# A change to a kernel

A Trainium2 kernel in raw Bass. Each change is traced through the code before it is run; then its result is given, and at the end why.

## The inputs

From the reference program:

~~~python
kernel_name = 'mk_macaron_d1_jaxref_r8_874bb7'
~~~

The reference program's inputs, by name, type and shape:

~~~text
L0_attn_x: float32 [4, 512, 128]
L0_attn_attn_W: float32 [128, 256]
L0_attn_attn_b: float32 [256]
L0_attn_freq_W: float32 [256, 64]
L0_attn_freq_b: float32 [64]
L0_attn_out_W: float32 [128, 128]
L0_attn_out_b: float32 [128]
L0_attn_proj_W: float32 [128, 128]
L0_attn_proj_b: float32 [128]
L0_attn_identity: float32 [128]
L0_ffn_norm_weight: float32 [128]
L0_ffn_router_w: float32 [8, 128]
L0_ffn_router_b: float32 [8]
L0_ffn_fc1_w: float32 [8, 512, 128]
L0_ffn_fc1_b: float32 [8, 512]
L0_ffn_fc2_w: float32 [8, 128, 512]
L0_ffn_fc2_b: float32 [8, 128]
~~~

## The kernel

This version passes the check below. Parts that the changes do not touch are left out, as marked.

~~~python
from contextlib import ExitStack
import numpy as np
import concourse.bass as bass
from concourse import mybir
BATCHES, SEQ, C = 4, 512, 128
P = 128
TOKENS = BATCHES * SEQ
TILES = TOKENS // P
TPB = SEQ // P
EXPERTS, FF = 8, 512
CAP = TOKENS // EXPERTS
FT = FF // P
CT = CAP // P
NF = 64
STEPS = (SEQ - 1).bit_length()
PAD = SEQ // 2
# ... lines 17 to 22 stand in the diff
SHIFTS = [26, 22, 18, 14, 10, 6, 2, 0]
SEGS = P // EXPERTS
# ... lines 25 to 28 left out
I32 = mybir.dt.int32
U32 = mybir.dt.uint32
# ... lines 31 to 37 stand in the diff
    f = np.zeros((P, CF_WIDTH), np.float32)
    at = {k: slice(o, o + w) for k, (o, w) in CF.items()}
# ... lines 40 to 42 left out
    f[:, at["below"]] = (e[:, None] == e[None]) & (g[:, None] < g[None])
    f[:, at["same"]] = e[:, None] == e[None]
# ... lines 45 to 54 stand in the diff
        i[:, DIGITS + d] = s
    i[:, DIGITS - 1] = np.where(g < 4, g, 0x40000000)
    return f, i
class Chain:
    def __init__(self, eng, sem):
        self.eng, self.sem, self.n, self.base = eng, sem, 0, 0
    def mark(self, ins):
        ins.then_inc(self.sem, 1)
        self.n += 1
    def wait(self):
        self.eng.wait_ge(self.sem, self.base + self.n)
    def link(self, ins):
        self.mark(ins)
        self.wait()
def build(nc, x, attn_w, attn_b, freq_w, freq_b, out_w, out_b, proj_w, proj_b, identity,
          norm_w, router_wt, router_b, blob, fc2_b, const_f, const_i, out):
    ctx = ExitStack()
    with ctx:
        def sb(name, shape, dt=F32):
            return ctx.enter_context(nc.sbuf_tensor(name, shape, dt))
        def sem(name):
            return ctx.enter_context(nc.semaphore(name))
        rows_dram = [nc.dram_tensor(f"rows{k}", [TOKENS, ROW], F32, kind="Internal").ap() for k in range(2)]
        acc_dram = [nc.dram_tensor(f"acc{k}", [TOKENS, C], F32, kind="Internal").ap() for k in range(2)]
        cf = sb("cf", [P, CF_WIDTH])
        ci = sb("ci", [P, 2 * DIGITS], I32)
        def const(name):
            o, w = CF[name]
            return cf[:, o:o + w]
        ident = const("ident")
        xres = sb("xres", [P, TILES, C])
        normed = sb("normed", [P, TILES, ROW])
        stats = sb("stats", [P, TILES, 6])
# ... lines 88 to 93 stand in the diff
        normed_t = sb("normed_t", [P, 2, SEQ])
        logits = sb("logits", [P, TILES, EXPERTS])
# ... lines 96 to 99 left out
        prob_et = sb("prob_et", [P, EXPERTS, TILES])
        prob_wide = sb("prob_wide", [P, TILES, EXPERTS, SEGS])
        prefix = sb("prefix", [P, 1], I32)
        cand = sb("cand", [P, 1], I32)
        digit = sb("digit", [P, 1], I32)
        passing = sb("passing", [P, 1])
        enough = sb("enough", [P, 1], BF16)
        compared = sb("compared", [P, TOKENS], BF16)
        prob_t = sb("prob_t", [P, P])
        above = sb("above", [P, P])
        equal = sb("equal", [P, P])
        equal_rank = sb("equal_rank", [P, P])
# ... lines 112 to 124 stand in the diff
        token_in = sb("token_in", [P, EXPERTS * CT])
        token_f = sb("token_f", [P, EXPERTS * CT])
        token_i = sb("token_i", [P, EXPERTS * CT], I32)
        gate_sum = sb("gate_sum", [P, TILES])
        gate_cap = sb("gate_cap", [P, TILES])
# ... lines 130 to 141 stand in the diff
        attn_b_sb = sb("attn_b_sb", [P, 2])
        freq_in = sb("freq_in", [P, 2, NF])
        freq_sb = sb("freq_sb", [P, 2, 2, NF])
        out_w_sb = sb("out_w_sb", [P, C])
        proj_w_sb = sb("proj_w_sb", [P, C])
        ident_col = sb("ident_col", [P, 1])
        rows3 = sb("rows3", [3, 3, C])
        rest3 = sb("rest3", [3, 2, 3 * C])
        parts3 = sb("parts3", [3, 3, 3 * C], BF16)
        pick3 = sb("pick3", [3, 2, 3 * C])
        bias3 = sb("bias3", [3, 3, C], BF16)
# ... lines 153 to 160 left out
        z_rec = sb("z_rec", [P, 2, TPB])
        gated = sb("gated", [P, 2, SEQ])
# ... lines 163 to 184 stand in the diff
        a_qv = sem("a_qv")
        a_f = sem("a_f")
        a_turns = sem("a_turns")
        a_frac = sem("a_frac")
        a_waves = sem("a_waves")
# ... lines 190 to 194 left out
        a_proj = sem("a_proj")
        a_res = sem("a_res")
        block = ctx.enter_context(nc.Block())
        x_tiles = x.rearrange("b (t p) c -> p (b t) c", p=P)
        out_tiles = out.rearrange("b (t p) c -> p (b t) c", p=P)
# ... lines 200 to 206 stand in the diff
            sp.dma_start(router_sb[:, :], router_wt).then_inc(s_const, 16)
            sp.dma_start(router_bias[:, :], router_b.rearrange("(a e) -> a e", a=1).to_broadcast([P, EXPERTS]))\
              .then_inc(s_const, 16)
            sp.dma_start(attn_w_sb[:, :], attn_w).then_inc(s_wts, 16)
            sp.dma_start(attn_b_sb[:, :], attn_b).then_inc(s_wts, 16)
# ... lines 212 to 221 left out
            def load_expert(f, e, par):
                sp.dma_start(weights[:, par, :], blob_e[bass.ds(e, 1), :, :].rearrange("a p n -> (a p) n"))\
                  .then_inc(f[f"weights{par}"], 16)
                sp.dma_start(fc2_bias[:, par, :], fc2_b[bass.ds(e, 1), :].to_broadcast([P, C]))\
                  .then_inc(f[f"weights{par}"], 16)
            for k in range(2):
                f = ffn[k]
                if k:
                    sp.wait_ge(ffn[0]["y"], EXPERTS)
                for par in range(2):
# ... lines 232 to 265 stand in the diff
                for c in range(CT):
# ... lines 267 to 293 stand in the diff
                    act.wait_ge(f["norm_ps"], b + 1)
                    if b >= 2:
# ... lines 296 to 301 stand in the diff
                for b in range(BATCHES):
                    tiles = slice(b * TPB, (b + 1) * TPB)
                    nc.scalar.activation(
                        prob_wide[:, tiles, :, :],
                        normed[:, tiles, C:ROW].rearrange("p t (e a) -> p t e a", a=1)
# ... lines 307 to 328 stand in the diff
                nc.scalar.activation(v[:, b, :], bank[3][:, :], ACT.Identity,
                                     bias=attn_b_sb[:, 1:2]).then_inc(a_qv, 1)
            def copy_q(b, u):
                act.wait_ge(a_qt, u + 1)
                nc.scalar.activation(q[:, b, PAD:PAD + SEQ], bank[b % 2][:, :], ACT.Copy).then_inc(a_q, 1)
# ... lines 334 to 357 left out
            ffn_act(1)
        @block.vector
# ... lines 360 to 396 stand in the diff
                    router_bias[:, :].rearrange("p (a e) -> p a e", a=1).to_broadcast([P, TILES, EXPERTS]), ALU.add))
                link(nc.vector.tensor_reduce(tok_max[:, :], logits[:, :, :], X, ALU.max))
                nc.vector.tensor_tensor(logits[:, :, :], logits[:, :, :], over_tiles(tok_max[:, :]),
                                        ALU.subtract).then_inc(f["centred"], 1)
# ... lines 401 to 403 left out
                nc.vector.tensor_tensor(normed[:, :, C:ROW], expd[:, :, :], over_tiles(tok_rec[:, :]),
                                        ALU.mult).then_inc(f["prob"], 1)
                nc.vector.tensor_tensor(
                    prob_et[:, :, :], expd[:, :, :].rearrange("p t e -> p e t"),
                    tok_rec[:, :].rearrange("p (a t) -> p a t", a=1).to_broadcast([P, EXPERTS, TILES]),
# ... lines 409 to 429 stand in the diff
                                                   accum_out=tile_cnt[:, 0:1]))
                nc.vector.tensor_scalar(equal[:, :], prob_t[:, :], thr, None, ALU.is_equal, ALU.add,
                                        accum_out=tile_cnt[:, 1:2]).then_inc(f["cnt"], 1)
                dve.wait_ge(f["cnt"], 1)
# ... lines 434 to 440 left out
                nc.vector.scalar_tensor_tensor(picked[:, :], picked_eq[:, :], 1.0, above[:, :], ALU.mult, ALU.add,
                                               accum_out=tile_cnt[:, 2:3]).then_inc(f["pcnt"], 1)
                dve.wait_ge(f["pcnt"], 1)
# ... lines 444 to 539 stand in the diff
                    dve.wait_ge(a_waves, u - 1)
                nc.vector.scalar_tensor_tensor(frac[:, b % 2, :], turns[:, b % 2, :], -ROUND, quad[:, b % 2, :],
                                               ALU.add, ALU.subtract).then_inc(a_frac, 1)
# ... lines 543 to 564 left out
                    unit_norm((b - 1) % BATCHES, u - 1)
            assert chain.n == n0 + per
# ... lines 567 to 585 stand in the diff
                for t in range(TPB):
                    ins = nc.tensor.transpose(bank[b % 2][:, t * P:(t + 1) * P], normed[:, b * TPB + t, 0:C], ident)
                ins.then_inc(ready, 1)
            def ffn_pe(k):
                f = ffn[k]
                def logit_tiles(b):
                    pe.wait_ge(f["norm_t"], b + 1)
                    for t in range(TPB):
                        g = b * TPB + t
                        ins = nc.tensor.matmul(bank[2][:, g * EXPERTS:(g + 1) * EXPERTS],
                                               normed_t[:, b % 2, t * P:(t + 1) * P], router_sb[:, :],
                                               start=True, stop=True)
# ... lines 598 to 603 stand in the diff
                logit_tiles(BATCHES - 1)
                pe.wait_ge(f["prob_et"], 1)
                nc.tensor.transpose(bank[0][:, 0:P], prob_et[:, :, :].rearrange("p e t -> p (e t)"), ident)\
                    .then_inc(f["prob_ps"], 1)
                for b in range(BATCHES):
                    pe.wait_ge(f["wide"], b + 1)
                    for t in range(TPB):
# ... lines 611 to 617 stand in the diff
                pe.wait_ge(f["cnt"], 1)
                nc.tensor.matmul(bank[1][:, 8:9], const("same"), tile_cnt[:, 0:1], start=True, stop=True)
                nc.tensor.matmul(bank[1][:, 9:10], const("below"), tile_cnt[:, 1:2], start=True, stop=True)\
                    .then_inc(f["cnt_ps"], 1)
                pe.wait_ge(f["pcnt"], 1)
                nc.tensor.matmul(bank[1][:, 16:17], const("below"), tile_cnt[:, 2:3], start=True, stop=True)\
                    .then_inc(f["pcnt_ps"], 1)
# ... lines 625 to 685 stand in the diff
                    pe.wait_ge(a_qv, b)
                for h in range(2):
                    ins = nc.tensor.matmul(bank[2 + h][:, :], attn_w_sb[:, h * C:(h + 1) * C], normed_t[:, b % 2, :],
# ... lines 689 to 717 left out
            def back(b, u, first=False):
                pe.wait_ge(a_qtok, u + 1)
                if not first:
                    pe.wait_ge(a_q, u - 1)
# ... lines 722 to 728 stand in the diff
                    scanned(u - 1, u - 1, first=u < 3)
# ... lines 730 to 762 left out
        fc1_b.reshape(EXPERTS, FT, P).transpose(0, 2, 1)], axis=2).reshape(EXPERTS * P, BLOB)
# ... lines 764 to 777 left out
~~~

## The check

Each version is built for the chip and then run in the instruction-level simulator with its race detector on. The run must end, and the outputs must be finite and agree with the reference within bounds. A version can fail by a data race, a semaphore race, a deadlock, NaN or inf, wrong values, a read of memory that it has not written, or a refusal by the build. The simulator fills memory that was never written with NaN and refuses most reads of bytes that still belong to an earlier tile.

## Change 1, to the kernel above

~~~diff
--- before.py
+++ after.py
@@ -17,6 +17,7 @@
 ROW = C + EXPERTS
 BLOB = FF + FT * C + FT
 LN_EPS, RMS_EPS, MM_EPS, GATE_EPS = 1e-5, 1e-5, 1e-6, 1e-9
+PER_TURN = float(1.0 / (2.0 * np.pi))
 ROUND = 1.5 * 2.0**23
 TWO_PI = 6.283185
 DIGITS = 8
@@ -31,7 +32,7 @@
 X = mybir.AxisListType.X
 CF = {}
 for _name, _width in (("ident", P), ("below", P), ("same", P), ("tile_of", TILES), ("slot", CAP), ("part", CT),
-                      ("parity", 2), ("third", 3), ("quarter", P), ("base", 1)):
+                      ("half", CT), ("parity", 2), ("third", 3), ("quarter", P), ("base", 2)):
     CF[_name] = (sum(w for _, w in CF.values()), _width)
 CF_WIDTH = sum(w for _, w in CF.values())
 def constant_tables():
@@ -45,10 +46,11 @@
     f[:, at["tile_of"]] = g[:, None] == np.arange(TILES)[None]
     f[:, at["slot"]] = np.arange(CAP)[None]
     f[:, at["part"]] = p[:, None] + P * np.arange(CT)[None]
+    f[:, at["half"]] = f[:, at["part"]] + 0.5
     f[:, at["parity"]] = (e % 2)[:, None] == np.arange(2)[None]
     f[:, at["third"]] = p[:, None] == np.arange(3)[None]
     f[:, at["quarter"]] = (np.arange(P) >= NF)[None] * 0.25
-    f[:, at["base"]] = (g * P)[:, None]
+    f[:, at["base"]] = (g * P)[:, None] * f[:, at["parity"]]
     i = np.zeros((P, 2 * DIGITS), np.int32)
     for d, s in enumerate(SHIFTS):
         i[:, d] = g << s
@@ -88,6 +90,7 @@
         mv = sb("mv", [P, TILES, 2])
         newton = sb("newton", [P, 3, TILES])
         newton_b = sb("newton_b", [P, TILES])
+        shift_by = sb("shift_by", [P, TILES])
         norm_col = sb("norm_col", [P, 1])
         router_sb = sb("router_sb", [P, EXPERTS])
         router_bias = sb("router_bias", [P, EXPERTS])
@@ -112,13 +115,12 @@
         picked_eq = sb("picked_eq", [P, P])
         picked = sb("picked", [P, P])
         rank = sb("rank", [P, P])
-        ranks_bf = sb("ranks_bf", [P, P], BF16)
+        ranks_bf = sb("ranks_bf", [P, 2, P], BF16)
         tile_cnt = sb("tile_cnt", [P, 3])
         allowed = sb("allowed", [P, 1])
         picked_end = sb("picked_end", [P, 1])
-        first_slot = sb("first_slot", [P, 1])
-        own = sb("own", [P, 2, CAP])
-        owner = sb("owner", [P, 2, CAP], BF16)
+        own = sb("own", [P, CAP])
+        owner = sb("owner", [P, CAP], BF16)
         gates_t = sb("gates_t", [P, P])
         same_bf = sb("same_bf", [P, P], BF16)
         before = sb("before", [P, EXPERTS * CT, P], BF16)
@@ -130,12 +132,11 @@
         gate_rec = sb("gate_rec", [P, TILES])
         weights = sb("weights", [P, 2, BLOB])
         fc2_bias = sb("fc2_bias", [P, 2, C])
-        taken = sb("taken", [P, 2, CT, ROW])
-        slot_gate = sb("slot_gate", [P, EXPERTS, CT])
+        taken = sb("taken", [P, EXPERTS, CT, ROW])
         taken_t = sb("taken_t", [P, 2, CAP])
         hidden = sb("hidden", [P, 2, FT, CAP])
         y_sum = sb("y_sum", [P, 2, CT, C])
-        y_gated = sb("y_gated", [P, 2, CT, C])
+        y_gated = sb("y_gated", [P, 4, CT, C])
         acc_sb = sb("acc_sb", [P, TILES, C])
         zeros = sb("zeros", [P, TPB * C])
         attn_w_sb = sb("attn_w_sb", [P, 2 * C])
@@ -163,22 +164,27 @@
         quad = ctx.enter_context(nc.psum_tensor("quad", [P, 4, SEQ], F32))
         bank = [ctx.enter_context(nc.psum_tensor(f"bank{i}", [P, SEQ], F32)) for i in range(4)]
         s_const = sem("s_const")
-        s_x = sem("s_x")
+        s_x = [sem(f"s_x{b}") for b in range(BATCHES)]
         s_wts = sem("s_wts")
         s_zeros = sem("s_zeros")
         s_setup = sem("s_setup")
+        s_attn_setup = sem("s_attn_setup")
         s_out = sem("s_out")
         s_dve = sem("s_dve")
         ffn = []
         for k in range(2):
             f = {}
-            for n in ("normed", "norm_ps", "norm_t", "logit", "centred", "exp", "prob", "cand_ps", "prob_t",
-                      "enough", "digit_ps", "cnt", "cnt_ps", "pcnt", "pcnt_ps", "owner", "rank_ps", "token",
-                      "gates", "gsum_ps", "gsum", "rows", "take_ps", "take_t", "hid_ps", "hid", "y_ps", "y", "acc",
-                      "back", "done", "prob_et", "prob_ps", "wide", "weights0", "weights1", "taken0", "taken1", "ranked"):
+            for n in ("normed", "normed_act", "shift", "norm_ps", "norm_t", "logit", "centred", "exp", "prob",
+                      "prob_et", "prob_ps", "prob_t", "wide", "cand_ps", "enough", "digit_ps", "cnt", "cnt_ps",
+                      "pcnt", "pcnt_ps", "owner", "rank_ps", "token_act", "token", "gates", "gsum_ps", "rows",
+                      "take_ps", "take_t", "hid_ps", "hid", "y_ps", "y", "acc", "res",
+                      "weights0", "weights1", *(f"taken{e}" for e in range(EXPERTS)),
+                      *(f"back{b}" for b in range(BATCHES))):
                 f[n] = sem(f"s{k}_{n}")
             ffn.append(f)
+        a_shift = sem("a_shift")
         a_normed = sem("a_normed")
+        a_normed_act = sem("a_normed_act")
         a_norm_ps = sem("a_norm_ps")
         a_norm_t = sem("a_norm_t")
         a_qv_ps = sem("a_qv_ps")
@@ -200,7 +206,9 @@
         blob_e = blob.rearrange("(e p) n -> e p n", p=P)
         @block.sync
         def _(sp):
-            sp.dma_start(xres[:, :, :], x_tiles).then_inc(s_x, 16)
+            for b in range(BATCHES):
+                tiles = slice(b * TPB, (b + 1) * TPB)
+                sp.dma_start(xres[:, tiles, :], x_tiles[:, tiles, :]).then_inc(s_x[b], 16)
             sp.dma_start(cf[:, :], const_f).then_inc(s_const, 16)
             sp.dma_start(ci[:, :], const_i).then_inc(s_const, 16)
             sp.dma_start(norm_col[:, :], norm_w.rearrange("(p a) -> p a", a=1)).then_inc(s_const, 16)
@@ -232,34 +240,39 @@
                     load_expert(f, par, par)
                 sp.wait_ge(f["prob"], 1)
                 sp.dma_start(rows_dram[k].rearrange("(t p) n -> p t n", p=P), normed[:, :, :]).then_inc(f["rows"], 16)
-                with sp.Fori(1, EXPERTS // 2) as i:
-                    for par in range(2):
-                        sp.wait_ge(f["y"], i * 2 + (par - 1))
-                        load_expert(f, i * 2 + par, par)
+                for e in range(2, EXPERTS):
+                    sp.wait_ge(f["y"], e - 1)
+                    load_expert(f, e, e % 2)
                 sp.wait_ge(f["acc"], 16 * BATCHES + 32 * EXPERTS)
                 for b in range(BATCHES):
-                    sp.dma_start(acc_sb[:, b * TPB:(b + 1) * TPB, :],
-                                 acc_dram[k].rearrange("(t p) c -> p t c", p=P)[:, b * TPB:(b + 1) * TPB, :])\
-                      .then_inc(f["back"], 16)
-            sp.wait_ge(ffn[1]["done"], 1)
-            sp.dma_start(out_tiles, xres[:, :, :]).then_inc(s_out, 16)
-            sp.wait_ge(s_out, 16)
+                    tiles = slice(b * TPB, (b + 1) * TPB)
+                    sp.dma_start(acc_sb[:, tiles, :], acc_dram[k].rearrange("(t p) c -> p t c", p=P)[:, tiles, :])\
+                      .then_inc(f[f"back{b}"], 16)
+            for b in range(BATCHES):
+                tiles = slice(b * TPB, (b + 1) * TPB)
+                sp.wait_ge(ffn[1]["res"], b + 1)
+                sp.dma_start(out_tiles[:, tiles, :], xres[:, tiles, :]).then_inc(s_out, 16)
+            sp.wait_ge(s_out, 16 * BATCHES)
         @block.gpsimd
         def _(pool):
             nc.gpsimd.memset(zeros[:, :], 0.0).then_inc(s_zeros, 1)
             nc.gpsimd.memset(ones3[:, :], 1.0).then_inc(s_setup, 1)
+            pool.wait_ge(s_wts, 16 * 10)
+            nc.gpsimd.tensor_copy(q[:, :, 0:PAD], ident_col[:, :].rearrange("p (a b) -> p a b", a=1)
+                                  .to_broadcast([P, BATCHES, PAD])).then_inc(s_attn_setup, 1)
             pool.wait_ge(s_zeros, 1)
             for k in range(2):
                 for b in range(BATCHES):
                     pool.dma_start(acc_dram[k].rearrange("(p t) c -> p (t c)", p=P)[:, b * TPB * C:(b + 1) * TPB * C],
                                    zeros[:, :]).then_inc(ffn[k]["acc"], 16)
             def gather(f, k, e):
+                pool.wait_ge(f["token"], e // 2 + 1)
                 for c in range(CT):
                     n = e * CT + c
                     nc.gpsimd.indirect_dma_start(
-                        out=taken[:, e % 2, c, :], out_offset=None, in_=rows_dram[k],
+                        out=taken[:, e, c, :], out_offset=None, in_=rows_dram[k],
                         in_offset=bass.IndirectOffsetOnAxis(ap=token_i[:, n:n + 1], axis=0))\
-                      .then_inc(f[f"taken{e % 2}"], 16)
+                      .then_inc(f[f"taken{e}"], 16)
             def scatter(f, k, e):
                 pool.wait_ge(f["acc"], 16 * BATCHES + 32 * e)
                 pool.wait_ge(f["y"], e + 1)
@@ -267,27 +280,30 @@
                     n = e * CT + c
                     nc.gpsimd.indirect_dma_start(
                         out=acc_dram[k], out_offset=bass.IndirectOffsetOnAxis(ap=token_i[:, n:n + 1], axis=0),
-                        in_=y_gated[:, e % 2, c, :], in_offset=None, compute_op=ALU.add).then_inc(f["acc"], 16)
+                        in_=y_gated[:, e % 4, c, :], in_offset=None, compute_op=ALU.add).then_inc(f["acc"], 16)
             for k in range(2):
                 f = ffn[k]
-                pool.wait_ge(f["token"], 1)
                 pool.wait_ge(f["rows"], 16)
-                gather(f, k, 0)
-                gather(f, k, 1)
+                ahead = 4
+                for e in range(ahead):
+                    gather(f, k, e)
                 for e in range(EXPERTS):
-                    if e + 2 < EXPERTS:
-                        pool.wait_ge(f["take_t"], e + 1)
-                        gather(f, k, e + 2)
                     scatter(f, k, e)
-                if k:
-                    break
-                pool.wait_ge(s_wts, 16 * 10)
-                nc.gpsimd.tensor_copy(q[:, :, 0:PAD], ident_col[:, :].rearrange("p (a b) -> p a b", a=1)
-                                      .to_broadcast([P, BATCHES, PAD])).then_inc(s_setup, 1)
+                    if e + ahead < EXPERTS:
+                        gather(f, k, e + ahead)
         @block.scalar
         def _(act):
+            def normalise_odd(b, ready):
+                for g in range(b * TPB + 1, (b + 1) * TPB, 2):
+                    ins = nc.scalar.activation(normed[:, g, 0:C], xres[:, g, :], ACT.Identity,
+                                               bias=shift_by[:, g:g + 1], scale=newton[:, 1, g:g + 1])
+                ins.then_inc(ready, 1)
             def ffn_act(k):
                 f = ffn[k]
+                nc.scalar.preload_act_table(ACT.Exp)
+                act.wait_ge(f["shift"], 1)
+                normalise_odd(0, f["normed_act"])
+                normalise_odd(1, f["normed_act"])
                 if k == 0:
                     act.wait_ge(s_const, 16 * 5)
                 for b in range(BATCHES):
@@ -296,6 +312,8 @@
                         act.wait_ge(f["logit"], b - 1)
                     nc.scalar.activation(normed_t[:, b % 2, :], bank[b % 2][:, :], ACT.Copy, scale=norm_col[:, 0:1])\
                       .then_inc(f["norm_t"], 1)
+                    if b < 2:
+                        normalise_odd(b + 2, f["normed_act"])
                 act.wait_ge(f["centred"], 1)
                 nc.scalar.activation(expd[:, :, :], logits[:, :, :], ACT.Exp).then_inc(f["exp"], 1)
                 act.wait_ge(f["prob"], 1)
@@ -307,22 +325,33 @@
                         .to_broadcast([P, TPB, EXPERTS, SEGS]), ACT.Copy).then_inc(f["wide"], 1)
                 act.wait_ge(f["prob_ps"], 1)
                 nc.scalar.activation(prob_t[:, :], bank[0][:, 0:P], ACT.Copy).then_inc(f["prob_t"], 1)
-                with act.Fori(0, EXPERTS // 2) as i:
-                    for par in range(2):
-                        for half in range(2):
-                            act.wait_ge(f["hid_ps"], i * 4 + (2 * par + half + 1))
-                            for t in range(2):
-                                ft = 2 * half + t
-                                ins = nc.scalar.activation(
-                                    hidden[:, par, ft, :], quad[:, 2 * par + half, t * CAP:(t + 1) * CAP], ACT.Gelu,
-                                    bias=weights[:, par, FF + FT * C + ft:FF + FT * C + ft + 1])
-                            ins.then_inc(f["hid"], 1)
+                for n in range(4):
+                    act.wait_ge(f["rank_ps"], n + 1)
+                    ins = nc.scalar.activation(before[:, 4 * n + 3, 0:P - 1], quad[:, n, 3 * P:4 * P - 1], ACT.Sign,
+                                               bias=const("half")[:, 1:2], scale=-1.0,
+                                               accum_out=token_in[:, 4 * n + 3:4 * n + 4])
+                    ins.then_inc(f["token_act"], 1)
+                for e in range(EXPERTS):
+                    for half in range(2):
+                        act.wait_ge(f["hid_ps"], 2 * e + half + 1)
+                        for t in range(2):
+                            ft = 2 * half + t
+                            ins = nc.scalar.activation(
+                                hidden[:, e % 2, ft, :], quad[:, 2 * (e % 2) + half, t * CAP:(t + 1) * CAP], ACT.Gelu,
+                                bias=weights[:, e % 2, FF + FT * C + ft:FF + FT * C + ft + 1])
+                        ins.then_inc(f["hid"], 1)
             ffn_act(0)
+            nc.scalar.preload_act_table(ACT.Sin)
+            act.wait_ge(a_shift, 1)
+            normalise_odd(0, a_normed_act)
+            normalise_odd(1, a_normed_act)
             for b in range(BATCHES):
                 act.wait_ge(a_norm_ps, b + 1)
                 if b >= 2:
                     act.wait_ge(a_qv_ps, b - 1)
                 nc.scalar.activation(normed_t[:, b % 2, :], bank[b % 2][:, :], ACT.Copy).then_inc(a_norm_t, 1)
+                if b < 2:
+                    normalise_odd(b + 2, a_normed_act)
                 act.wait_ge(a_qv_ps, b + 1)
                 nc.scalar.activation(q[:, b, PAD:PAD + SEQ], bank[2][:, :], ACT.Identity,
                                      bias=attn_b_sb[:, 0:1])
@@ -360,37 +389,36 @@
         def _(dve):
             chain = Chain(dve, s_dve)
             link = chain.link
-            def token_stats(tiles):
-                for g in tiles:
-                    link(nc.vector.bn_stats(stats[:, g, :], xres[:, g, :]))
-                for g in tiles:
-                    ins = nc.vector.bn_aggr(mv[:, g, :], stats[:, g, :])
-                    chain.mark(ins)
+            def token_stats(b):
+                for g in range(b * TPB, (b + 1) * TPB):
+                    chain.mark(nc.vector.bn_stats(stats[:, g, :], xres[:, g, :]))
                 chain.wait()
-            def inverse_root(mul, add):
+                for g in range(b * TPB, (b + 1) * TPB):
+                    chain.mark(nc.vector.bn_aggr(mv[:, g, :], stats[:, g, :]))
+            def inverse_root(mul, add, ready):
                 val, y, y2 = newton[:, 0, :], newton[:, 1, :], newton[:, 2, :]
                 link(nc.vector.tensor_scalar(val, mv[:, :, 1], mul, add, ALU.mult, ALU.add))
                 link(nc.vector.tensor_scalar(y.bitcast(I32), val.bitcast(I32), -0.5, 1597463007.0,
                                              ALU.mult, ALU.add))
-                for _ in range(4):
+                for _ in range(3):
                     link(nc.vector.tensor_tensor(y2, y, y, ALU.mult))
                     link(nc.vector.scalar_tensor_tensor(newton_b[:, :], y2, -0.5, val, ALU.mult, ALU.mult))
                     link(nc.vector.scalar_tensor_tensor(y, newton_b[:, :], 1.5, y, ALU.add, ALU.mult))
-            def normalise(ready, per):
-                for g in range(TILES):
-                    ins = nc.vector.tensor_scalar(normed[:, g, 0:C], xres[:, g, :], mv[:, g, 0:1],
-                                                  newton[:, 1, g:g + 1], ALU.subtract, ALU.mult)
-                    if g % per == per - 1:
-                        ins.then_inc(ready, 1)
+                nc.vector.scalar_tensor_tensor(shift_by[:, :], mv[:, :, 0], -1.0, y, ALU.mult, ALU.mult)\
+                    .then_inc(ready, 1)
+            def normalise_even(ready):
+                for b in range(BATCHES):
+                    for g in range(b * TPB, (b + 1) * TPB, 2):
+                        ins = nc.vector.tensor_scalar(normed[:, g, 0:C], xres[:, g, :], mv[:, g, 0:1],
+                                                      newton[:, 1, g:g + 1], ALU.subtract, ALU.mult)
+                    ins.then_inc(ready, 1)
             def over_tiles(a):
                 return a.rearrange("p (t a) -> p t a", a=1).to_broadcast([P, TILES, EXPERTS])
             def ffn_dve(k):
                 f = ffn[k]
-                token_stats(range(TILES))
-                inverse_root(1.0 + RMS_EPS, LN_EPS * RMS_EPS)
-                normalise(f["normed"], TPB)
-                if k == 0:
-                    dve.wait_ge(s_const, 16 * 5)
+                chain.wait()
+                inverse_root(1.0 + RMS_EPS, LN_EPS * RMS_EPS, f["shift"])
+                normalise_even(f["normed"])
                 dve.wait_ge(f["logit"], BATCHES)
                 link(nc.vector.tensor_tensor(
                     logits[:, :, :], bank[2][:, 0:P].rearrange("p (t e) -> p t e", e=EXPERTS),
@@ -409,21 +437,24 @@
                     ALU.mult).then_inc(f["prob_et"], 1)
                 link(nc.vector.memset(prefix[:, :], 0))
                 dve.wait_ge(f["cand_ps"], 1)
-                n0, per = chain.n, 4
-                with dve.Fori(0, DIGITS) as d:
-                    chain.base = d * per
-                    link(nc.vector.tensor_tensor(cand[:, :], prefix[:, :], ci[:, bass.ds(d, 1)], ALU.bitwise_or))
+                link(nc.vector.tensor_tensor(cand[:, :], prefix[:, :], ci[:, 0:1], ALU.bitwise_or))
+                for d in range(DIGITS):
                     link(nc.vector.tensor_scalar(compared[:, :], quad[:, :, :].rearrange("p a b -> p (a b)"),
                                                  cand[:, :].bitcast(F32), None, ALU.is_ge, ALU.add,
                                                  accum_out=passing[:, :]))
                     nc.vector.tensor_scalar(enough[:, :], passing[:, :], float(CAP), None, ALU.is_ge)\
                         .then_inc(f["enough"], 1)
+                    last = d == DIGITS - 1
+                    if not last:
+                        link(nc.vector.tensor_tensor(cand[:, :], prefix[:, :], ci[:, d + 1:d + 2], ALU.bitwise_or))
                     dve.wait_ge(f["digit_ps"], d + 1)
                     link(nc.vector.tensor_scalar(digit[:, :], bank[1][:, 0:1], -1.0, None, ALU.add))
-                    link(nc.vector.scalar_tensor_tensor(prefix[:, :], digit[:, :], ci[:, bass.ds(d + DIGITS, 1)],
-                                                        prefix[:, :], ALU.logical_shift_left, ALU.bitwise_or))
-                assert chain.n == n0 + per, chain.n - n0
-                chain.base, chain.n = 0, n0 + per * DIGITS
+                    shift = ci[:, DIGITS + d:DIGITS + d + 1]
+                    if not last:
+                        chain.mark(nc.vector.scalar_tensor_tensor(cand[:, :], digit[:, :], shift, cand[:, :],
+                                                                  ALU.logical_shift_left, ALU.bitwise_or))
+                    link(nc.vector.scalar_tensor_tensor(prefix[:, :], digit[:, :], shift, prefix[:, :],
+                                                        ALU.logical_shift_left, ALU.bitwise_or))
                 thr = prefix[:, :].bitcast(F32)
                 dve.wait_ge(f["prob_t"], 1)
                 chain.mark(nc.vector.tensor_scalar(above[:, :], prob_t[:, :], thr, None, ALU.is_gt, ALU.add,
@@ -444,96 +475,99 @@
                 nc.vector.tensor_tensor(gates_t[:, :], prob_t[:, :], picked[:, :], ALU.mult).then_inc(f["gates"], 1)
                 link(nc.vector.tensor_tensor_scan(rank[:, :], picked[:, :], picked[:, :], 0.0, ALU.add, ALU.bypass))
                 dve.wait_ge(f["pcnt_ps"], 1)
-                link(nc.vector.tensor_copy(first_slot[:, :], bank[1][:, 16:17]))
-                link(nc.vector.tensor_tensor(picked_end[:, :], first_slot[:, :], tile_cnt[:, 2:3], ALU.add))
-                link(nc.vector.tensor_scalar(ranks_bf[:, 0:P - 1], rank[:, 0:P - 1], first_slot[:, :], None, ALU.add))
-                link(nc.vector.tensor_copy(ranks_bf[:, P - 1:P], const("base")))
+                first_slot = bank[1][:, 16:17]
                 for par in range(2):
-                    link(nc.vector.tensor_scalar(own[:, par, :], const("slot"), picked_end[:, :],
-                                                 const("parity")[:, par:par + 1], ALU.is_lt, ALU.mult))
-                    nc.vector.scalar_tensor_tensor(owner[:, par, :], const("slot"), first_slot[:, :], own[:, par, :],
-                                                   ALU.is_ge, ALU.mult).then_inc(f["owner"], 1)
+                    nc.vector.tensor_scalar(ranks_bf[:, par, 0:P - 1], rank[:, 0:P - 1], first_slot,
+                                            const("parity")[:, par:par + 1], ALU.add, ALU.mult)
+                link(nc.vector.tensor_tensor(picked_end[:, :], first_slot, tile_cnt[:, 2:3], ALU.add))
+                link(nc.vector.tensor_scalar(own[:, :], const("slot"), picked_end[:, :], None, ALU.is_lt))
+                nc.vector.scalar_tensor_tensor(owner[:, :], const("slot"), first_slot, own[:, :],
+                                               ALU.is_ge, ALU.mult).then_inc(f["owner"], 1)
                 for n in range(4):
+                    cols = slice(4 * n, 4 * n + 4)
                     dve.wait_ge(f["rank_ps"], n + 1)
-                    ranks = quad[:, n, :].rearrange("p (a b t) -> p a b t", a=2, b=CT)
-                    chain.mark(nc.vector.tensor_copy(token_f[:, 4 * n:4 * n + 4].rearrange("p (a b) -> p a b", a=2),
-                                                     ranks[:, :, :, P - 1]))
-                    for c in range(CT):
-                        dst = before[:, 4 * n:4 * n + 4, 0:P - 1].rearrange("p (a b) t -> p a b t", b=CT)[:, :, c, :]
-                        chain.mark(nc.vector.tensor_scalar(dst, ranks[:, :, c, 0:P - 1], const("part")[:, c:c + 1],
-                                                           None, ALU.is_le))
-                chain.wait()
-                link(nc.vector.tensor_reduce(token_in[:, :], before[:, :, 0:P - 1], X, ALU.add))
-                nc.vector.tensor_tensor(token_i[:, :], token_f[:, :], token_in[:, :], ALU.add).then_inc(f["token"], 1)
+                    ranks = quad[:, n, :].rearrange("p (m t) -> p m t", t=P)
+                    chain.mark(nc.vector.tensor_copy(token_f[:, cols], ranks[:, :, P - 1]))
+                    for m in range(3):
+                        chain.mark(nc.vector.tensor_scalar(
+                            before[:, 4 * n + m, 0:P - 1], ranks[:, m, 0:P - 1], const("part")[:, m % CT:m % CT + 1], None,
+                            ALU.is_le, ALU.add, accum_out=token_in[:, 4 * n + m:4 * n + m + 1]))
+                    dve.wait_ge(f["token_act"], n + 1)
+                    last_in = token_in[:, 4 * n + 3:4 * n + 4]
+                    link(nc.vector.tensor_scalar(last_in, last_in, 0.5, (P - 1) / 2, ALU.mult, ALU.add))
+                    nc.vector.tensor_tensor(token_i[:, cols], token_f[:, cols], token_in[:, cols],
+                                            ALU.add).then_inc(f["token"], 1)
                 dve.wait_ge(f["gsum_ps"], 1)
                 link(nc.vector.tensor_scalar(gate_cap[:, :], bank[3][:, 0:TILES], GATE_EPS, None, ALU.max))
                 link(nc.vector.reciprocal(gate_rec[:, :], gate_cap[:, :]))
                 link(nc.vector.tensor_scalar(gate_sum[:, :], gate_rec[:, :], 0.5, None, ALU.mult))
-                def evacuate(e, par):
+                def evacuate(e):
                     dve.wait_ge(f["take_ps"], e + 1)
-                    nc.vector.tensor_scalar(taken_t[:, par, :], bank[par][:, 0:CAP], norm_col[:, 0:1], None,
-                                            ALU.mult)
-                    nc.vector.tensor_copy(slot_gate[:, bass.ds(e, 1), :].rearrange("p a c -> p (a c)"),
-                                          taken[:, par, :, bass.ds(e + C, 1)].rearrange("p c a -> p (c a)"))\
-                        .then_inc(f["take_t"], 1)
-                def output(e, par, i):
+                    nc.vector.tensor_scalar(taken_t[:, e % 2, :], bank[e % 2][:, 0:CAP], norm_col[:, 0:1], None,
+                                            ALU.mult).then_inc(f["take_t"], 1)
+                def output(e):
                     dve.wait_ge(f["y_ps"], e + 1)
-                    dve.wait_ge(f["acc"], e * 32 + (16 * BATCHES - 32))
+                    if e >= 4:
+                        dve.wait_ge(f["acc"], 16 * BATCHES + 32 * (e - 3))
                     link(nc.vector.tensor_tensor(
-                        y_sum[:, par, :, :], bank[2 + par][:, 0:CAP].rearrange("p (a c) -> p a c", a=CT),
-                        fc2_bias[:, par, :].rearrange("p (a c) -> p a c", a=1).to_broadcast([P, CT, C]), ALU.add))
+                        y_sum[:, e % 2, :, :], bank[2 + e % 2][:, 0:CAP].rearrange("p (a c) -> p a c", a=CT),
+                        fc2_bias[:, e % 2, :].rearrange("p (a c) -> p a c", a=1).to_broadcast([P, CT, C]), ALU.add))
                     for c in range(CT):
-                        ins = nc.vector.tensor_scalar(y_gated[:, par, c, :], y_sum[:, par, c, :],
-                                                      slot_gate[:, bass.ds(e, 1), c], None, ALU.mult)
+                        ins = nc.vector.tensor_scalar(y_gated[:, e % 4, c, :], y_sum[:, e % 2, c, :],
+                                                      taken[:, e, c, C + e:C + e + 1], None, ALU.mult)
                     ins.then_inc(f["y"], 1)
-                evacuate(0, 0)
-                evacuate(1, 1)
-                n0, per = chain.n, 2
-                with dve.Fori(0, EXPERTS // 2 - 1) as i:
-                    chain.base = i * per
-                    for par in range(2):
-                        evacuate(i * 2 + (par + 2), par)
-                        output(i * 2 + par, par, i)
-                chain.base, chain.n = 0, n0 + per * (EXPERTS // 2 - 1)
-                for par in range(2):
-                    output(EXPERTS - 2 + par, par, 0)
-                for b in range(BATCHES):
-                    dve.wait_ge(f["back"], 16 * BATCHES)
-                    for g in range(b * TPB, (b + 1) * TPB):
-                        ins = nc.vector.scalar_tensor_tensor(xres[:, g, :], acc_sb[:, g, :], gate_sum[:, g:g + 1],
-                                                             xres[:, g, :], ALU.mult, ALU.add)
+                if k == 0:
+                    attention_setup()
+                evacuate(0)
+                for e in range(1, EXPERTS):
+                    evacuate(e)
+                    if e >= 2:
+                        output(e - 2)
+                output(EXPERTS - 2)
+                output(EXPERTS - 1)
+            def residual(k, b):
+                f = ffn[k]
+                dve.wait_ge(f[f"back{b}"], 16)
+                for g in range(b * TPB, (b + 1) * TPB):
+                    ins = nc.vector.scalar_tensor_tensor(xres[:, g, :], acc_sb[:, g, :], gate_sum[:, g:g + 1],
+                                                         xres[:, g, :], ALU.mult, ALU.add)
+                    if g < (b + 1) * TPB - 1:
                         chain.mark(ins)
-                chain.wait()
-            dve.wait_ge(s_wts, 16 * 10)
-            link(nc.vector.tensor_scalar(
-                freq_sb[:, :, :, :].rearrange("p h d n -> p (h d) n"),
-                freq_in[:, :, :].rearrange("p h (d n) -> p h d n", d=1).to_broadcast([P, 2, 2, NF]),
-                float(1.0 / (2.0 * np.pi)), None, ALU.mult)) if False else None
-            for h in range(2):
-                for d in range(2):
-                    nc.vector.tensor_scalar(freq_sb[:, h, d, :], freq_in[:, h, :], float(1.0 / (2.0 * np.pi)), None,
-                                            ALU.mult)
+                ins.then_inc(f["res"], 1)
+                dve.wait_ge(f["res"], b + 1)
+            def attention_setup():
+                dve.wait_ge(s_wts, 16 * 10)
+                for h in range(2):
+                    for d in range(2):
+                        nc.vector.tensor_scalar(freq_sb[:, h, d, :], freq_in[:, h, :], PER_TURN, None, ALU.mult)
+                link(nc.vector.tensor_scalar(rows3[:, 0, :], rows3[:, 0, :], PER_TURN, None, ALU.mult))
+                link(nc.vector.tensor_tensor(rows3[:, 0, :], rows3[:, 0, :], const("quarter")[0:3, :], ALU.add))
+                rows_flat = rows3[:, :, :].rearrange("p a c -> p (a c)")
+                link(nc.vector.tensor_copy(parts3[:, 0, :], rows_flat))
+                link(nc.vector.tensor_tensor(rest3[:, 0, :], rows_flat, parts3[:, 0, :], ALU.subtract))
+                link(nc.vector.tensor_copy(parts3[:, 1, :], rest3[:, 0, :]))
+                link(nc.vector.tensor_tensor(rest3[:, 1, :], rest3[:, 0, :], parts3[:, 1, :], ALU.subtract))
+                link(nc.vector.tensor_copy(parts3[:, 2, :], rest3[:, 1, :]))
+                third = const("third")
+                link(nc.vector.tensor_scalar(pick3[:, 0, :], parts3[:, 0, :], third[0:3, 0:1], None, ALU.mult))
+                link(nc.vector.scalar_tensor_tensor(pick3[:, 1, :], parts3[:, 1, :], third[0:3, 1:2], pick3[:, 0, :],
+                                                    ALU.mult, ALU.add))
+                nc.vector.scalar_tensor_tensor(bias3[:, :, :].rearrange("p a c -> p (a c)"), parts3[:, 2, :],
+                                               third[0:3, 2:3], pick3[:, 1, :], ALU.mult, ALU.add)\
+                    .then_inc(s_attn_setup, 1)
+            for b in range(BATCHES):
+                dve.wait_ge(s_x[b], 16)
+                token_stats(b)
             dve.wait_ge(s_const, 16 * 5)
-            link(nc.vector.tensor_scalar(rows3[:, 0, :], rows3[:, 0, :], float(1.0 / (2.0 * np.pi)), None, ALU.mult))
-            link(nc.vector.tensor_tensor(rows3[:, 0, :], rows3[:, 0, :], const("quarter")[0:3, :], ALU.add))
-            rows_flat = rows3[:, :, :].rearrange("p a c -> p (a c)")
-            link(nc.vector.tensor_copy(parts3[:, 0, :], rows_flat))
-            link(nc.vector.tensor_tensor(rest3[:, 0, :], rows_flat, parts3[:, 0, :], ALU.subtract))
-            link(nc.vector.tensor_copy(parts3[:, 1, :], rest3[:, 0, :]))
-            link(nc.vector.tensor_tensor(rest3[:, 1, :], rest3[:, 0, :], parts3[:, 1, :], ALU.subtract))
-            link(nc.vector.tensor_copy(parts3[:, 2, :], rest3[:, 1, :]))
-            third = const("third")
-            link(nc.vector.tensor_scalar(pick3[:, 0, :], parts3[:, 0, :], third[0:3, 0:1], None, ALU.mult))
-            link(nc.vector.scalar_tensor_tensor(pick3[:, 1, :], parts3[:, 1, :], third[0:3, 1:2], pick3[:, 0, :],
-                                                ALU.mult, ALU.add))
-            link(nc.vector.scalar_tensor_tensor(bias3[:, :, :].rearrange("p a c -> p (a c)"), parts3[:, 2, :],
-                                                third[0:3, 2:3], pick3[:, 1, :], ALU.mult, ALU.add))
+            nc.vector.tensor_copy(ranks_bf[:, :, P - 1], const("base"))
             nc.vector.tensor_copy(same_bf[:, :], const("same")).then_inc(s_setup, 1)
-            dve.wait_ge(s_x, 16)
             ffn_dve(0)
-            token_stats(range(TILES))
-            inverse_root(1.0, LN_EPS)
-            normalise(a_normed, TPB)
+            for b in range(BATCHES):
+                residual(0, b)
+                token_stats(b)
+            chain.wait()
+            inverse_root(1.0, LN_EPS, a_shift)
+            normalise_even(a_normed)
             def fractions(b, u, first=False):
                 dve.wait_ge(a_turns, u + 1)
                 if not first:
@@ -567,19 +601,24 @@
             chain.base, chain.n = 0, n0 + per * (STEPS - 1)
             units = STEPS * BATCHES
             unit_norm(3, units - 1)
+            def add_projected(b):
+                dve.wait_ge(a_proj, b + 1)
+                link(nc.vector.tensor_tensor(
+                    xres[:, b * TPB:(b + 1) * TPB, :], bank[2 + b % 2][:, :].rearrange("p (t c) -> p t c", c=C),
+                    xres[:, b * TPB:(b + 1) * TPB, :], ALU.add))
+                token_stats(b)
             for b in range(BATCHES):
                 dve.wait_ge(a_q, units - BATCHES + b + 1)
                 if b >= 2:
                     dve.wait_ge(a_proj, b - 1)
                 nc.vector.tensor_tensor(gated[:, b % 2, :], q[:, b, PAD:PAD + SEQ], v[:, b, :],
                                         ALU.mult).then_inc(a_gated, 1)
-                dve.wait_ge(a_proj, b + 1)
-                chain.mark(nc.vector.tensor_tensor(
-                    xres[:, b * TPB:(b + 1) * TPB, :], bank[2 + b % 2][:, :].rearrange("p (t c) -> p t c", c=C),
-                    xres[:, b * TPB:(b + 1) * TPB, :], ALU.add))
-            chain.wait()
+                if b >= 1:
+                    add_projected(b - 1)
+            add_projected(BATCHES - 1)
             ffn_dve(1)
-            nc.vector.engine_nop().then_inc(ffn[1]["done"], 1)
+            for b in range(BATCHES):
+                residual(1, b)
         @block.tensor
         def _(pe):
             def transposes(b, ready, ps_free=None):
@@ -598,6 +637,7 @@
                     ins.then_inc(f["logit"], 1)
                 for b in range(BATCHES):
                     pe.wait_ge(f["normed"], b + 1)
+                    pe.wait_ge(f["normed_act"], b + 1)
                     transposes(b, f["norm_ps"])
                     if b >= 1:
                         logit_tiles(b - 1)
@@ -611,7 +651,7 @@
                         ins = nc.tensor.transpose(quad[:, b, t * P:(t + 1) * P],
                                                   prob_wide[:, b * TPB + t, :, :].rearrange("p e j -> p (e j)"), ident)
                 ins.then_inc(f["cand_ps"], 1)
-                with pe.Fori(0, DIGITS) as d:
+                for d in range(DIGITS):
                     pe.wait_ge(f["enough"], d + 1)
                     nc.tensor.matmul(bank[1][:, 0:1], same_bf[:, :], enough[:, :], start=True, stop=True)\
                         .then_inc(f["digit_ps"], 1)
@@ -625,61 +665,55 @@
                 pe.wait_ge(f["gates"], 1)
                 nc.tensor.matmul(bank[3][:, 0:TILES], gates_t[:, :], const("tile_of"), start=True, stop=True)\
                     .then_inc(f["gsum_ps"], 1)
-                pe.wait_ge(f["owner"], 2)
+                pe.wait_ge(f["owner"], 1)
                 for e in range(EXPERTS):
                     quarter = slice(32 * (e // 2), 32 * (e // 2) + 32)
                     for c in range(CT):
                         n = e * CT + c
                         ins = nc.tensor.matmul(quad[:, n // 4, (n % 4) * P:(n % 4 + 1) * P],
-                                               owner[quarter, e % 2, c * P:(c + 1) * P], ranks_bf[quarter, :],
+                                               owner[quarter, c * P:(c + 1) * P], ranks_bf[quarter, e % 2, :],
                                                start=True, stop=True)
                     if e % 2:
                         ins.then_inc(f["rank_ps"], 1)
-                def take(par, arrived):
-                    pe.wait_ge(f[f"taken{par}"], arrived)
+                def take(e):
+                    pe.wait_ge(f[f"taken{e}"], 32)
                     for c in range(CT):
-                        ins = nc.tensor.transpose(bank[par][:, c * P:(c + 1) * P], taken[:, par, c, 0:C], ident)
+                        ins = nc.tensor.transpose(bank[e % 2][:, c * P:(c + 1) * P], taken[:, e, c, 0:C], ident)
                     ins.then_inc(f["take_ps"], 1)
-                def fc1(e, par, arrived):
+                def fc1(e):
                     pe.wait_ge(f["take_t"], e + 1)
-                    pe.wait_ge(f[f"weights{par}"], arrived)
+                    pe.wait_ge(f[f"weights{e % 2}"], 32 * (e // 2 + 1))
                     for ft in range(FT):
-                        ins = nc.tensor.matmul(quad[:, 2 * par + ft // 2, (ft % 2) * CAP:(ft % 2 + 1) * CAP],
-                                               weights[:, par, ft * P:(ft + 1) * P], taken_t[:, par, :],
+                        ins = nc.tensor.matmul(quad[:, 2 * (e % 2) + ft // 2, (ft % 2) * CAP:(ft % 2 + 1) * CAP],
+                                               weights[:, e % 2, ft * P:(ft + 1) * P], taken_t[:, e % 2, :],
                                                start=True, stop=True)
                         if ft % 2:
                             ins.then_inc(f["hid_ps"], 1)
-                def fc2(e, par):
+                def fc2(e):
                     for c in range(CT):
                         for ft in range(FT):
                             if c == 0 and ft % 2 == 0:
-                                pe.wait_ge(f["hid"], e * 2 + (ft // 2 + 1))
-                            ins = nc.tensor.matmul(bank[2 + par][:, c * P:(c + 1) * P],
-                                                   hidden[:, par, ft, c * P:(c + 1) * P],
-                                                   weights[:, par, FF + ft * C:FF + (ft + 1) * C],
+                                pe.wait_ge(f["hid"], 2 * e + ft // 2 + 1)
+                            ins = nc.tensor.matmul(bank[2 + e % 2][:, c * P:(c + 1) * P],
+                                                   hidden[:, e % 2, ft, c * P:(c + 1) * P],
+                                                   weights[:, e % 2, FF + ft * C:FF + (ft + 1) * C],
                                                    start=ft == 0, stop=ft == FT - 1)
                     ins.then_inc(f["y_ps"], 1)
-                pe.wait_ge(f["token"], 1)
-                take(0, 32)
-                fc1(0, 0, 32)
-                take(1, 32)
-                pe.wait_ge(f["gsum_ps"], 1)
-                with pe.Fori(0, EXPERTS // 2 - 1) as i:
-                    fc1(i * 2 + 1, 1, i * 32 + 32)
-                    take(0, i * 32 + 64)
-                    fc2(i * 2, 0)
-                    fc1(i * 2 + 2, 0, i * 32 + 64)
-                    take(1, i * 32 + 64)
-                    fc2(i * 2 + 1, 1)
-                last = EXPERTS // 2
-                fc1(EXPERTS - 1, 1, 32 * last)
-                fc2(EXPERTS - 2, 0)
-                fc2(EXPERTS - 1, 1)
+                pe.wait_ge(f["token"], 4)
+                take(0)
+                for e in range(EXPERTS):
+                    if e + 1 < EXPERTS:
+                        take(e + 1)
+                    fc1(e)
+                    if e:
+                        fc2(e - 1)
+                fc2(EXPERTS - 1)
             pe.wait_ge(s_const, 16 * 5)
             pe.wait_ge(s_setup, 2)
             ffn_pe(0)
             for b in range(BATCHES):
                 pe.wait_ge(a_normed, b + 1)
+                pe.wait_ge(a_normed_act, b + 1)
                 transposes(b, a_norm_ps)
                 pe.wait_ge(a_norm_t, b + 1)
                 if b:
@@ -722,7 +756,7 @@
                 for t in range(TPB):
                     ins = nc.tensor.transpose(bank[b % 2][:, t * P:(t + 1) * P], q_tok[:, b % 2, t, :], ident)
                 ins.then_inc(a_qt, 1)
-            pe.wait_ge(s_setup, 3)
+            pe.wait_ge(s_attn_setup, 2)
             for u in range(BATCHES):
                 phases(u, u, 1, first=True)
                 if u >= 1:
~~~

### Trace

1. Hunks in order.
 - Constants: PER_TURN; new table "half" (CT wide); "base" widened to 2 and masked by parity.
 - Buffers: shift_by; ranks_bf [P,2,P]; own and owner lose the parity axis; first_slot and slot_gate go; taken has 8 slots; y_gated has 4.
 - Semaphores: s_x per batch; s_attn_setup, shift, normed_act, token_act, res, taken2..7 and back0..3 added; gsum, back, done and ranked dropped.
 - Sync: per-batch x loads, back loads and output stores; the expert loop is unrolled.
 - Pool: q pad copy moves to the start; four gathers run ahead.
 - ACT: normalises odd tiles, preloads tables, does one Sign count per quad bank.
 - DVE: 3 Newton steps, even tiles only, unrolled digit loop, PSUM first_slot, token per bank, attention_setup inside ffn 0, per-batch residual, delayed add_projected.
 - PE: extra normed_act waits, unrolled digits, new take/fc1/fc2 order.

2. Table order. "base" reads `f[:, at["parity"]]`, written two lines above; "half" reads "part", also written above. (g*P)[:,None] times [P,2] fits the width 2. The largest value is 15*128 = 1920, exact in BF16. Ranks stay at or below 256, also exact.

3. Odd and even tiles. ACT waits `f["shift"]`, raised by the DVE op after the linked last write of y, so newton and shift_by are ready. xres arrives through DVE's s_x waits. ACT produces normed_act 1 and 2, then 3 after copying b=0 and 4 after b=1. PE for b=2 needs 3, and its bank[0] is free because logit_tiles(0) waited norm_t 1. No cycle. Does the rows DMA see the odd tiles? It waits prob, which follows logit 4, which follows normed_act 4. The attention pass has the same shape, with a_qv_ps waits after the normalise calls.

4. Newton with three steps: a start error near 3.4% goes to about 1.8e-3, 5e-6, then fp32 rounding. x*y - mean*y differs from (x-mean)*y by rounding only.

5. Digit loop. d=0: cand = prefix|ci[0], linked. `compared` is linked before cand is rewritten as prefix|ci[1]. After digit_ps 1, cand gets digit<<shift by a marked op, prefix by a linked op, and the link covers both. So cand equals new prefix|ci[d+1]. At d=7 both cand updates are skipped. `enough` is rewritten only after digit_ps d+1, so PE has read it.

6. Ranks. first_slot is now `bank[1][:, 16:17]`, used as a pointer scalar and as the only PSUM tensor input of picked_end. The Trainium skill's Vector page requires two pointer scalars to share a dtype; both are fp32. PE's next write to bank[1] is take(1), after token 4. Moving the parity mask from owner to ranks_bf gives the same product. Column P-1 is written once at setup and is outside 0:P-1 in both passes.

7. Token count. Bank n holds m=0..3, and rank_ps n+1 follows expert 2n+1. DVE counts m=0..2 with accum_out. ACT computes Sign(half - rank) over 127 values; the .5 prevents zero, so the sum is count - (127-count). `0.5, (P - 1) / 2` gives 0.5*sum + 63.5 = count. For column 4n+3, c=1, matching `const("half")[:,1:2]`. DVE waits token_act n+1 before it touches that column. gather(e) waits e//2+1 and uses columns 2e, 2e+1, inside bank e//2's group.

8. Can ACT and DVE read quad bank n at the same time? Both wait only rank_ps n+1. ACT reads columns 3P..4P-2 while DVE reads column P-1 of each block and m=0..2. Nothing orders them. The PSUM page says that reads against reads on one bank and quadrant by two engines raise a collision on the chip. No byte is written by either, so this is no data race in the ordinary sense; whether the simulator's detector counts read pairs cannot be told from the printed lines. It stays open as the main doubt. Writes to these banks are ordered: fc1(0) follows token 4, which follows token_act 4 and the linked DVE reads.

9. Expert pipeline. PE: take0; take1, fc1(0); take2, fc1(1), fc2(0); and so on to fc1(7), fc2(6), fc2(7). take(2) on bank[0] follows fc1(0), which waited take_t 1. DVE: ev0, ev1, ev2, out0, ev3, out1, ..., ev7, out5, out6, out7. Middle, fc2(4) on bank[2]: it follows fc1(5), whose take_t 6 means ev5, which follows out(2)'s linked read. Last, fc2(7) on bank[3] needs out(5) finished, yet ev7 precedes out5. fc1(7) also waits `weights1` 128, whose load waited y 6, raised by out(5). That closes it. Hidden slots: fc1(e+2) is issued after fc2(e).

10. Pool against DVE. Gathers 0..3 precede scatter(0), which needs y 1 from out(0), needing only ev2. gather(4) follows scatter(0), and ev4 is after out(1). out(4) waits acc 64+32 = 96, meaning scatter 0 landed, before reusing y_gated[0]; out(7) waits 64+128 for scatter 3. scatter(e) waits 64+32e, so no two scatters share a threshold. Each taken{e} gets exactly 32, and each back{b} exactly 16. The removed PE gsum_ps wait is covered: fc2(1) on bank[3] follows take_t 3, after the linked gate_cap read.

11. Setup moves. s_setup now has two raises and PE waits 2; s_attn_setup has Pool's and DVE's, and PE waits 2. s_wts 160 depends on Sync's early loads, whose printed part has no earlier wait. attention_setup uses "quarter" and "third" after DVE's s_const wait.

12. Residual and projection. residual(0,b) waits res b+1 on the last of four in-order ops before token_stats(b). Output store b waits ffn[1] res b+1. gated(b) now comes before add_projected(b-1); bank[2+b%2] is rewritten by projection b+2, which needs gated(b+2), issued after linked add_projected(b). PE's projection lines are left out; the printed order is enough if projection waits a_gated.

13. Space and names. taken grows 6528 bytes and y_gated 2048 per partition, own and owner shrink; small growth. Per-pass semaphores are 49, 98 for two, with the rest below the 256 on the core, of which some are reserved. `preload_act_table` is a new builder call on which the Trainium skill does not speak.

14. Weighing: no deadlock, uninitialised read or wrong arithmetic follows from the printed lines. The riskiest new access is the shared read of quad bank n by ACT and DVE; its bytes are protected by rank_ps before and by `dve.wait_ge(f["token_act"], n + 1)` after, leaving only a read-read bank conflict. The forecast is a pass, with that conflict as the first alternative.

Verdict before the run: it passes the check (chance of passing: 66 in 100).

### Result

The version failed with a data race.

~~~text
PsumBankConflict: PSUM bank conflict (core 0): Activation READ(quad) and the earlier DVE READ(quad) both use PSUM bank 0, partitions 0-31, and nothing orders them: the earlier instruction is DVE instruction #127 and engine Activation is only synchronized with DVE instructions through #123.
Prior Instruction I-880 : DVE TensorScalarPtr out=[dt.bfloat16@before_set+256:[[2048, 128], [1, 127]], dt.float32@token_in_set+2:[[16, 128], [1, 1]]] in=[dt.float32@quad_set+256:[[2048, 128], [1, 127]], dt.float32@cf_set+656:[[795, 128], [1, 1]]] op0=AluOpType.is_le reverse0=False op1=AluOpType.add reverse1=False apply_transpose=False is_tensor_scalar_addr=False is_scalar_tensor_tensor=False is_tensor_tensor_scan=False negate_second_output=False  update:S[s_dve]++1
Current Instruction I-429 : ACT Activation wait:S[s0_rank_ps]>=1 out=[dt.bfloat16@before_set+384:[[2048, 128], [1, 127]], dt.float32@token_in_set+3:[[16, 128], [1, 1]]] in=[dt.float32@quad_set+384:[[2048, 128], [1, 127]], dt.float32@cf_set+659:[[795, 128], [1, 1]], -1, 0] func=ActivationFunctionType.Sign  update:S[s0_token_act]++1
~~~

## Trying a fix

Step 8 found this: the message pairs ACT's Sign at `quad_set+384` with DVE instruction #127 at `quad_set+256`, both in bank 0 behind `rank_ps` 1. Placing DVE's existing `token_act` wait before its bank reads orders all four banks without adding a semaphore.

~~~diff
--- before.py
+++ after.py
@@ -487,4 +487,5 @@
                     cols = slice(4 * n, 4 * n + 4)
                     dve.wait_ge(f["rank_ps"], n + 1)
+                    dve.wait_ge(f["token_act"], n + 1)
                     ranks = quad[:, n, :].rearrange("p (m t) -> p m t", t=P)
                     chain.mark(nc.vector.tensor_copy(token_f[:, cols], ranks[:, :, P - 1]))
@@ -493,5 +494,4 @@
                             before[:, 4 * n + m, 0:P - 1], ranks[:, m, 0:P - 1], const("part")[:, m % CT:m % CT + 1], None,
                             ALU.is_le, ALU.add, accum_out=token_in[:, 4 * n + m:4 * n + m + 1]))
-                    dve.wait_ge(f["token_act"], n + 1)
                     last_in = token_in[:, 4 * n + 3:4 * n + 4]
                     link(nc.vector.tensor_scalar(last_in, last_in, 0.5, (P - 1) / 2, ALU.mult, ALU.add))
~~~

DVE now reads bank n only after ACT's Sign has raised `token_act` n+1. ACT waits only `rank_ps` there, so no cycle arises, and it may still count bank n+1 beside DVE's bank n. The arithmetic, semaphore counts and space stay as they were. The remaining risk is a later fault hidden by the early stop, in the expert pipeline or the partly printed attention code; the printed orders there recount cleanly. Chance of passing: 84 in 100.

The patched version passed the check.

The patched version passed, which confirms that the missing order was the only fault the check found. The patch cures it: ACT's Sign of a bank now completes before DVE reads that bank. It gives up overlap within one bank only; ACT may still read bank n+1 beside DVE's bank n. DVE's kept `rank_ps` wait is now implied by `token_act`. The patched version was not run on a chip.

## Why change 1 failed

The rule comes from the Trainium skill's PSUM page: any two different engines on one bank and 32-partition quadrant collide if they overlap, read with read included, even at disjoint columns. Before the change DVE alone read the ranks, and ACT came back to `quad` only after `hid_ps`, behind `token`.

A chip is harmed if the reads overlap: the page measured error 1004 and mostly wrong data for ScalarE read against VectorE read. That this kernel's reads overlap in time was not run.

The trace in hindsight. Step 8 found the exact pair and then let it go: "No byte is written by either, so this is no data race in the ordinary sense". It left open whether the check counts read pairs. The PSUM page it cites includes them, and two waits on the same `rank_ps` value, with no wait of either engine on the other between them and those reads, settled the missing order before the run. Step 14 then ranked a certain unordered pair below a pass.

Step 7 looked at `token_act` only for the column of `token_in` and not for the bank.

Step 13 counted right: the printed list has 37 plain names, 8 `taken` and 4 `back`, which is 49, so 98 for two passes stands. Its `taken` growth is right too: from 2·2·136·4 = 2176 to 8·2·136·4 = 8704 bytes is 6528. Step 2 places the "parity" line two lines above "base"; it stands three above, and nothing turns on that. The pipeline orders of steps 9 and 10 hold, and the patched version keeps those lines and passed.

To carry over. When two of TensorE, ScalarE and VectorE use one PSUM bank, check that semaphores order every pair of accesses by different engines in the same bank and quadrant, reads against reads and disjoint columns included. A shared wait on the producer orders neither engine against the other.
